# A change to a kernel

A Trainium2 kernel in Tile for eight cores. Each change is traced through the code before it is run; then its result is given, and at the end why.

## The inputs

From the reference program:

~~~python
kernel_name = 'mk_hybrid_d1_jaxref_r4_0f8b5d'
~~~

The reference program's inputs, by name, type and shape, before any split over the cores:

~~~text
L0_attn_a_x: bfloat16 [1, 2048, 512]
L0_attn_a_q_kernel: bfloat16 [512, 512]
L0_attn_a_k_kernel: bfloat16 [512, 128]
L0_attn_a_v_kernel: bfloat16 [512, 128]
L0_attn_a_out_kernel: bfloat16 [512, 512]
L0_attn_b_W_in: bfloat16 [512, 2096]
L0_attn_b_conv_w: bfloat16 [1056, 4]
L0_attn_b_conv_b: bfloat16 [1056]
L0_attn_b_A_log: bfloat16 [16]
L0_attn_b_D_skip: bfloat16 [16]
L0_attn_b_dt_bias: bfloat16 [16]
L0_attn_b_norm_w: bfloat16 [1024]
L0_attn_b_W_out: bfloat16 [1024, 512]
L0_ffn_gate_w: bfloat16 [1408, 512]
L0_ffn_up_w: bfloat16 [1408, 512]
L0_ffn_down_w: bfloat16 [512, 1408]
L0_ffn_gate_s: bfloat16 [1408]
L0_ffn_up_s: bfloat16 [1408]
L0_ffn_down_s: bfloat16 [512]
~~~

## The kernel

This version passes the check below. Parts that the changes do not touch are left out, as marked.

~~~python
import numpy as np
import concourse.bass as bass
from concourse import mybir
BF = mybir.dt.bfloat16
F32 = mybir.dt.float32
I32 = mybir.dt.int32
AF = mybir.ActivationFunctionType
ALU = mybir.AluOpType
AX = mybir.AxisListType
ALLCORES = ("core_a", "core_b", "hbm")
GRP = [list(range(8))]
NI = 11
def input_shard_spec():
    return {"L0_attn_a_x": (None, ALLCORES, None)}
def _tables():
    import ml_dtypes
    p = np.arange(128)
    ident = np.eye(128)
    t1 = (p[:, None] > p[None, :]).astype(np.float32)
    t2 = (p[:, None] <= p[None, :]).astype(np.float32)
    bd = ((p[:, None] // 16) == (np.arange(512)[None, :] // 64)).astype(np.float32)
    ones = np.ones((128, 128))
# ... lines 23 to 29 left out
    rope = np.concatenate([cos, sin], 1).astype(ml_dtypes.bfloat16)
# ... lines 31 to 38 left out
def kernel(tc, ins, outs):
    nc = tc.nc
    V, S, T, G = nc.vector, nc.scalar, nc.tensor, nc.gpsimd
# ... lines 42 to 49 left out
    with ExitStack() as es:
        P = es.enter_context(tc.sbuf_pool(name="pp", bufs=1))
        W = es.enter_context(tc.sbuf_pool(name="ww", bufs=2))
        def pt(shape, dt, name):
            return P.tile(shape, dt, name=name)
        def wt(shape, dt, name, bufs=None):
            return W.tile(shape, dt, name=name, tag=name, **({} if bufs is None else {"bufs": bufs}))
        P0P = tc.sbuf_pool(name="p0s", bufs=1)
        P0 = P0P.__enter__()
        def w0(shape, dt, name):
            return P0.tile(shape, dt, name=name, tag=name, bufs=2)
        def p0t(shape, dt, name):
            return P0.tile(shape, dt, name=name)
# ... lines 63 to 68 left out
        nc.scalar.dma_start(out=cst[:], in_=const_d[:, :])
        ident = cst[:, 0:128]
        T1 = cst[:, 128:256]
        T2 = cst[:, 256:384]
        ones = cst[:, 384:512]
        bdm = cst[:, 512:1024]
        wqkv = p0t([128, 4, 768], BF, "wqkv")
        nc.sync.dma_start(out=wqkv[:, :, 512:640], in_=ins["L0_attn_a_k_kernel"].rearrange("(k p) n -> p k n", p=128))
        nc.scalar.dma_start(out=wqkv[:, :, 640:768], in_=ins["L0_attn_a_v_kernel"].rearrange("(k p) n -> p k n", p=128))
        rope = pt([128, 2, 64], BF, "rope")
        nc.sync.dma_start(out=rope[:], in_=rope_d[bass.ds(pid * 256, 256), :].rearrange("(n p) c -> p n c", p=128))
        nc.sync.dma_start(out=wqkv[:, :, 0:512], in_=ins["L0_attn_a_q_kernel"].rearrange("(k p) n -> p k n", p=128))
        gw = p0t([128, 2, 512], BF, "gw")
        uw = p0t([128, 2, 512], BF, "uw")
        dw = p0t([128, 2, 4, 128], BF, "dw")
        gs = pt([128, 2], BF, "gs")
        us = pt([128, 2], BF, "us")
        dsc = pt([128, 4], BF, "dsc")
        wo = pt([128, 4, 512], BF, "wo")
        win = pt([128, 4, 2096], BF, "win")
        wout = pt([128, 8, 512], BF, "wout")
        tab = pt([128, 72], F32, "tab")
        cw = pt([128, 8, 4], BF, "cw")
        cwB = pt([128, 4], BF, "cwB")
        cwC = pt([128, 4], BF, "cwC")
        cbr = pt([1, 1056], BF, "cbr")
        dtb = pt([1, 16], BF, "dtb")
        alog = pt([128, 16], BF, "alog")
        dsk = pt([128, 8], BF, "dsk")
        nw = pt([128, 8], BF, "nw")
        with nc.allow_non_contiguous_dma(reason="small parameter loads"):
            for a in range(2):
                o = pid * 128 + 384 * a
                nc.sync.dma_start(out=gw[:, a, :], in_=ins["L0_ffn_gate_w"][bass.ds(o, 128), :])
                nc.sync.dma_start(out=uw[:, a, :], in_=ins["L0_ffn_up_w"][bass.ds(o, 128), :])
                nc.sync.dma_start(out=dw[:, a], in_=ins["L0_ffn_down_w"].rearrange("(k p) i -> p k i", p=128)[:, :, bass.ds(o, 128)])
                nc.sync.dma_start(out=gs[:, a : a + 1], in_=ins["L0_ffn_gate_s"].rearrange("(p o) -> p o", o=1)[bass.ds(o, 128), :])
                nc.sync.dma_start(out=us[:, a : a + 1], in_=ins["L0_ffn_up_s"].rearrange("(p o) -> p o", o=1)[bass.ds(o, 128), :])
            nc.sync.dma_start(out=dsc[:], in_=ins["L0_ffn_down_s"].rearrange("(n p) -> p n", p=128))
            nc.sync.dma_start(out=tab[:], in_=tab_d[bass.ds(pid * 128, 128), :])
            nc.sync.dma_start(out=cw[:], in_=ins["L0_attn_b_conv_w"][0:1024, :].rearrange("(k p) w -> p k w", p=128))
            for h in range(8):
                nc.sync.dma_start(out=cwB[16 * h : 16 * h + 16, :], in_=ins["L0_attn_b_conv_w"][1024:1040, :])
                nc.sync.dma_start(out=cwC[16 * h : 16 * h + 16, :], in_=ins["L0_attn_b_conv_w"][1040:1056, :])
            nc.sync.dma_start(out=cbr[:], in_=ins["L0_attn_b_conv_b"].rearrange("(o c) -> o c", o=1))
            nc.sync.dma_start(out=dtb[:], in_=ins["L0_attn_b_dt_bias"].rearrange("(o c) -> o c", o=1))
            nc.sync.dma_start(
                out=alog[:], in_=ins["L0_attn_b_A_log"].rearrange("(o c) -> o c", o=1).to_broadcast([128, 16])
            )
            for e in range(2):
                nc.sync.dma_start(
                    out=dsk[64 * e : 64 * e + 64, :],
                    in_=ins["L0_attn_b_D_skip"].rearrange("(k e) -> e k", e=2)[e : e + 1, :].to_broadcast([64, 8]),
                )
            nc.sync.dma_start(out=nw[:], in_=ins["L0_attn_b_norm_w"].rearrange("(k p) -> p k", p=128))
        eps = pt([128, 2], F32, "eps")
        V.memset(eps[:, 0:1], 1e-5)
        V.memset(eps[:, 1:2], 1e-6)
        def rsq_act(var, n, scale, eps_col, name):
            l = wt([128, n], F32, name + "_l")
            S.activation(l[:], var, AF.Ln, bias=eps[:, eps_col : eps_col + 1], scale=scale)
            r = wt([128, n], F32, name + "_r")
            S.activation(r[:], l[:], AF.Exp, scale=-0.5)
            return r
        def rsq_newton(var, eps_v, name):
            v = wt([128, 1], F32, name + "_v")
            V.tensor_scalar(v[:], var, eps_v, None, op0=ALU.add)
# ... lines 136 to 141 left out
            for it in range(3):
# ... lines 143 to 146 left out
                y = y2
            return y
        def layernorm_T(src, dst, bank, fast=False):
            st = wt([128, 6], F32, "bst")
            V.bn_stats(st[:], src)
            mv = wt([128, 2], F32, "bmv")
            V.bn_aggr(mv[:], st[:])
            if fast:
                r = rsq_act(mv[:, 1:2], 1, 1.0, 0, "lnr")
            else:
                r = rsq_newton(mv[:, 1:2], 1e-5, "lnn")
            xn = wt([128, 512], BF, "xn")
            V.tensor_scalar(xn[:], src, mv[:, 0:1], r[:], op0=ALU.subtract, op1=ALU.mult)
            tp = bank(BF)
            for k in range(4):
                T.transpose(tp[:, 128 * k : 128 * k + 128], xn[:, 128 * k : 128 * k + 128], ident)
            V.tensor_copy(dst, tp[:, 0:512].rearrange("p (k t) -> p k t", k=4))
        def rsq(var, scale, eps_col, name):
            return rsq_act(var, 1, scale, eps_col, name)
        KVW = 256 + 2 * 136
        send = p0t([128, KVW], BF, "send")
        vsend = send[:, 256:KVW].rearrange("p (c g d) -> p c g d", c=2, g=4)
        V.memset(send[:, 256:KVW], 1.0)
        kv = pt([128, 8, KVW], BF, "kv")
        qT = pt([128, 2, 2, 4, 128], BF, "qT")
        PS = tc.psum_pool(name="p0", bufs=1)
        ps0 = PS.__enter__()
        def p0bank(dt=F32):
            return ps0.tile([128, 512] if dt == F32 else [128, 1024], dt, name="b0" if dt == F32 else "b016", tag="b0", bufs=3)
        xnT1 = p0t([128, 2, 4, 128], BF, "xnT1")
        pk = ps0.tile([128, 2, 256], F32, name="pk")
        pq = [ps0.tile([128, 512], F32, name=f"pq{h}") for h in range(2)]
        for h in range(2):
            layernorm_T(xt[:, h, :], xnT1[:, h], p0bank, fast=True)
            for k in range(4):
                T.matmul(pk[:, h, :], lhsT=xnT1[:, h, k, :], rhs=wqkv[:, k, 512:768], start=(k == 0), stop=(k == 3))
        ssk = pt([128, 2], F32, "ssk")
        ssq = pt([128, 2], F32, "ssq")
        def rope_apply(src, r, h, nh, nm):
            b = w0([128, nh, 2, 16], BF, "b" + nm)
            V.tensor_copy(b[:].rearrange("p a b c -> p (a b c)"), src)
            rr = w0([128, 64], BF, "rr" + nm)
            V.tensor_scalar(rr[:], rope[:, h, :], r, None, op0=ALU.mult)
            a = w0([128, nh, 32], BF, "a" + nm)
            bb = w0([128, nh, 2, 16], BF, "bb" + nm)
            V.tensor_tensor(a[:], b[:].rearrange("p a b c -> p a (b c)"), rr[:, 0:32].unsqueeze(1).to_broadcast([128, nh, 32]), op=ALU.mult)
            for e in range(2):
                sb = rr[:, 32 + 16 * e : 48 + 16 * e].unsqueeze(1).to_broadcast([128, nh, 16])
                V.tensor_tensor(bb[:, :, e, :], b[:, :, 1 - e, :], sb, op=ALU.mult)
            return a, bb
        for h in range(2):
            sq = w0([128, 128], BF, "sqk")
            S.activation(sq[:], pk[:, h, 0:128], AF.Square, accum_out=ssk[:, h : h + 1])
        rk = rsq_act(ssk[:], 2, 1.0 / 128, 1, "rmsk")
        pkt = p0bank()
        for h in range(2):
            a, bb = rope_apply(pk[:, h, 0:128], rk[:, h : h + 1], h, 4, "k")
            f = w0([128, 128], BF, "fk")
            V.tensor_tensor(f[:], a[:].rearrange("p a b -> p (a b)"), bb[:].rearrange("p a b c -> p (a b c)"), op=ALU.add)
            S.activation(vsend[:, h, :, 0:32], pk[:, h, 128:256].rearrange("p (g d) -> p g d", g=4), AF.Copy)
            for u in range(2):
                T.matmul(
                    pkt[64 * h : 64 * h + 64, 128 * u : 128 * u + 128],
                    lhsT=f[:, 64 * u : 64 * u + 64],
                    rhs=ident,
                    start=True,
                    stop=True,
                    tile_position=(0, 64 * h),
                    skip_group_check=True,
                )
        V.tensor_copy(send[:, 0:256], pkt[:, 0:256])
        with tc.collective(replica_groups=GRP, shared_outs=[kv[:]], sems=1) as cc:
            (rs,) = cc.sems
            inc = cc.remote_dma_broadcast_einops(kv[:], send[:], remote_sem=rs, repeat="R p c -> S p R c")
            cc.wait_inc(rs, inc, acquire=[kv[:]])
        with nc.allow_non_contiguous_dma(reason="weight loads"):
            for w_, src in (
                (wo, ins["L0_attn_a_out_kernel"].rearrange("(k p) n -> p k n", p=128)),
                (win, ins["L0_attn_b_W_in"].rearrange("(k p) n -> p k n", p=128)),
                (wout, ins["L0_attn_b_W_out"].rearrange("(k p) n -> p k n", p=128)),
            ):
                G.tensor_copy(w_[0:1, 0, 0:1], kv[0:1, 0, 0:1])
                nc.sync.dma_start(out=w_[:], in_=src)
        for h in range(2):
            for k in range(4):
                T.matmul(pq[h][:], lhsT=xnT1[:, h, k, :], rhs=wqkv[:, k, 0:512], start=(k == 0), stop=(k == 3))
        for h in range(2):
            sq = w0([128, 512], BF, "sqq")
            S.activation(sq[:], pq[h][:], AF.Square, accum_out=ssq[:, h : h + 1])
        rq = rsq_act(ssq[:], 2, 1.0 / 512, 1, "rmsq")
        for h in range(2):
            a, bb = rope_apply(pq[h][:], rq[:, h : h + 1], h, 16, "q")
            f = w0([128, 2, 4, 2, 32], BF, "fq")
            for u in range(2):
                V.tensor_tensor(
                    f[:, u].rearrange("p j e d -> p e j d"),
                    a[:].rearrange("p (u e j) d -> p u e j d", u=2, e=2)[:, u],
                    bb[:].rearrange("p (u e j) b c -> p u e j (b c)", u=2, e=2)[:, u],
                    op=ALU.add,
                )
            for u in range(2):
                pt_ = p0bank()
                for j in range(4):
                    for c in range(2):
                        T.matmul(
                            pt_[64 * c : 64 * c + 64, 128 * j : 128 * j + 128],
                            lhsT=f[:, u, j].rearrange("p e d -> p (e d)"),
                            rhs=ident,
                            start=True,
                            stop=True,
                            tile_position=(0, 64 * c),
                            skip_group_check=True,
                        )
                V.tensor_copy(qT[:, h, u].rearrange("p j t -> p (j t)"), pt_[:])
        f32s = pt([128, 64], F32, "f32s")
        def f32copy(off, src, n):
            V.tensor_copy(f32s[:, off : off + n], src)
            return f32s[:, off : off + n]
        gsf = f32copy(0, gs[:], 2)
        usf = f32copy(2, us[:], 2)
        dsf = f32copy(4, dsc[:], 4)
        wsend = p0t([128, 2, 3, 512], BF, "wsend")
        WA = [pt([128, 8, 3, 512], BF, f"WA{a}") for a in range(2)]
        for a in range(2):
            V.tensor_scalar(gw[:, a, :], gw[:, a, :], gsf[:, a : a + 1], None, op0=ALU.mult)
            V.tensor_scalar(uw[:, a, :], uw[:, a, :], usf[:, a : a + 1], None, op0=ALU.mult)
            for k in range(4):
                V.tensor_scalar(dw[:, a, k, :], dw[:, a, k, :], dsf[:, k : k + 1], None, op0=ALU.mult)
            tp = p0bank(BF)
            for k in range(4):
                T.transpose(tp[:, 128 * k : 128 * k + 128], gw[:, a, 128 * k : 128 * k + 128], ident)
                T.transpose(tp[:, 512 + 128 * k : 640 + 128 * k], uw[:, a, 128 * k : 128 * k + 128], ident)
            V.tensor_copy(wsend[:, a, 0:2, :].rearrange("p n c -> p (n c)"), tp[:])
            tp = p0bank(BF)
            for k in range(4):
                T.transpose(tp[:, 128 * k : 128 * k + 128], dw[:, a, k, :], ident)
            V.tensor_copy(wsend[:, a, 2, :], tp[:, 0:512])
        for a in range(2):
            with tc.collective(replica_groups=GRP, shared_outs=[WA[a][:]], sems=1) as cc:
                (rs,) = cc.sems
                ov = WA[a][:].rearrange("p r n c -> p r (n c)")
                inc = cc.remote_dma_broadcast_einops(ov, wsend[:, a].rearrange("p n c -> p (n c)"), remote_sem=rs, repeat="R p c -> S p R c")
                cc.wait_inc(rs, inc, acquire=[WA[a][:]])
        PS.__exit__(None, None, None)
        P0P.__exit__(None, None, None)
        LATE = es.enter_context(tc.sbuf_pool(name="late", bufs=1, reuse_waits="tile"))
        def lt_(shape, dt, name):
            return LATE.tile(shape, dt, name=name)
        def unit(n):
            return (0, n) if n < 8 else (1, n - 3)
        def gT(k, n):
            a, r = unit(n)
            return WA[a][:, r, 0, 128 * k : 128 * k + 128]
        def uT(k, n):
            a, r = unit(n)
            return WA[a][:, r, 1, 128 * k : 128 * k + 128]
        def dT(n):
            a, r = unit(n)
            return WA[a][:, r, 2, :]
        PSA = tc.psum_pool(name="pa", bufs=1)
        pa = PSA.__enter__()
        def mbank(dt=F32):
            if dt == F32:
                return pa.tile([128, 512], F32, name="mb", tag="mb")
            return pa.tile([128, 1024], BF, name="mb16", tag="mb")
        encT = pt([128, 2, 4, 128], BF, "encT")
        SC = float(1.0 / np.sqrt(np.float32(32.0)))
        def attention(h):
            def scores(u, r):
                sp = [pa.tile([128, 2, 512], F32, name="sp", tag="sp", bufs=3) for _ in range(2)]
                for c in range(2):
                    for e in range(2):
                        o = 64 * c + 32 * e
                        T.matmul(
                            sp[c][:, e, :],
                            lhsT=kv[o : o + 32, r, 128 * u : 128 * u + 128],
                            rhs=qT[o : o + 32, h, u].rearrange("p j t -> p (j t)"),
                            start=True,
                            stop=True,
                            tile_position=(o, 0),
                        )
                return sp
            steps = [(u, r) for u in range(2) for r in range(8)]
            nxt = scores(*steps[0])
            for i, (u, r) in enumerate(steps):
                sp = nxt
                if r == 0:
                    acc = pa.tile([128, 8, 34], F32, name="acc", tag="acc")
                prs = []
                for c in range(2):
                    pr = wt([128, 2, 512], BF, "pr", bufs=4)
                    S.activation(pr[:], sp[c][:], AF.Exp, scale=SC)
                    prs.append(pr)
                if i + 1 < len(steps):
                    nxt = scores(*steps[i + 1])
                for c in range(2):
                    for e in range(2):
                        for j in range(4):
                            o = 256 + 136 * c + 34 * (2 * u + e)
                            T.matmul(
                                acc[:, 4 * e + j, 0:33],
                                lhsT=prs[c][:, e, 128 * j : 128 * j + 128],
                                rhs=kv[:, r, o : o + 33],
                                start=(r == 0 and c == 0 and e == 0 and j == 0),
                                stop=(r == 7 and c == 1 and e == 1 and j == 3),
                                skip_group_check=True,
                            )
                if r == 7:
                    rcp = wt([128, 8], F32, "rcp")
                    V.reciprocal(rcp[:], acc[:, :, 32])
                    enc = wt([128, 8, 32], BF, "enc")
                    V.tensor_tensor(enc[:], acc[:, :, 0:32], rcp[:].unsqueeze(2).to_broadcast([128, 8, 32]), op=ALU.mult)
                    tp = mbank(BF)
                    ev = enc[:].rearrange("p a b -> p (a b)")
                    for e in range(2):
                        T.transpose(tp[:, 128 * e : 128 * e + 128], ev[:, 128 * e : 128 * e + 128], ident)
                    V.tensor_copy(encT[:, h, 2 * u : 2 * u + 2, :], tp[:, 0:256].rearrange("p (e t) -> p e t", e=2))
                yield
        A = pt([128, 16], F32, "A")
        winBC = pt([128, 4, 2, 8, 16], BF, "winBC")
        cbBC = pt([1, 2, 8, 16], BF, "cbBC")
        one_r = pt([1, 256], BF, "one_r")
        diag = lt_([128, 8, 4, 128], BF, "diag")
        diagB = lt_([128, 4, 128], BF, "diagB")
        diagC = lt_([128, 4, 128], BF, "diagC")
        diagD = lt_([128, 8, 128], BF, "diagD")
        zs = lt_([128, 8, 256], BF, "zs")
        xpre = lt_([128, 10, 259], BF, "xpre")
        cwf = pt([128, 40], F32, "cwf")
        def weights_b():
            V.memset(one_r[:], 1.0)
            for m in range(2):
                o = 2048 + 16 * m
                V.tensor_copy(winBC[:, :, m], win[:, :, o : o + 16].unsqueeze(2).to_broadcast([128, 4, 8, 16]))
                o = 1024 + 16 * m
                V.tensor_copy(cbBC[:, m], cbr[:, o : o + 16].unsqueeze(1).to_broadcast([1, 8, 16]))
            yield
            V.tensor_copy(cwf[:, 0:32], cw[:].rearrange("p k w -> p (k w)"))
            V.tensor_copy(cwf[:, 32:36], cwB[:])
            V.tensor_copy(cwf[:, 36:40], cwC[:])
            for k in range(8):
                for w in range(4):
                    V.tensor_scalar(diag[:, k, w, :], ident, cwf[:, 4 * k + w : 4 * k + w + 1], None, op0=ALU.mult)
                yield
            for w in range(4):
                V.tensor_scalar(diagB[:, w, :], ident, cwf[:, 32 + w : 33 + w], None, op0=ALU.mult)
                V.tensor_scalar(diagC[:, w, :], ident, cwf[:, 36 + w : 37 + w], None, op0=ALU.mult)
            dskf = f32copy(26, dsk[:], 8)
            nwf = f32copy(34, nw[:], 8)
            yield
            for k in range(8):
                V.tensor_scalar(diagD[:, k, :], ident, dskf[:, k : k + 1], None, op0=ALU.mult)
                V.tensor_scalar(wout[:, k, :], wout[:, k, :], nwf[:, k : k + 1], None, op0=ALU.mult)
                yield
            al = wt([128, 16], F32, "al")
            V.tensor_scalar(al[:], alog[:], 87.0, None, op0=ALU.min)
            ae = wt([128, 16], F32, "ae")
            S.activation(ae[:], al[:], AF.Exp)
            V.tensor_scalar(A[:], ae[:], -1.0, None, op0=ALU.mult)
            yield
        x1 = pt([128, 2, 512], F32, "x1")
        x2 = pt([128, 2, 512], F32, "x2")
        x3 = x1
        xn3T = pt([128, 4, 259], BF, "xn3T")
        def ffn(xin, h, xout, bank, tanh=False, fast=False):
            xT = wt([128, 4, 128], BF, "fxT")
            layernorm_T(xin, xT[:], bank, fast=fast)
            yield
            hid = wt([128, NI, 128], BF, "hid")
            sg = wt([128, NI, 128], BF, "sg")
            for n0 in range(0, NI, 4):
                n1 = min(NI, n0 + 4)
                w = (n1 - n0) * 128
                pg = bank()
                for n in range(n0, n1):
                    o = 128 * (n - n0)
                    for k in range(4):
                        T.matmul(pg[:, o : o + 128], lhsT=gT(k, n), rhs=xT[:, k, :], start=(k == 0), stop=(k == 3))
                    if tanh:
                        yield
                sgv = sg[:, n0:n1, :].rearrange("p n t -> p (n t)")
                if tanh:
                    gb = wt([128, 512], BF, "gb", bufs=1)
                    V.tensor_copy(gb[:, 0:w], pg[:, 0:w])
                    th = wt([128, 512], BF, "th", bufs=1)
                    S.activation(th[:, 0:w], gb[:, 0:w], AF.Tanh, scale=0.5)
                    hg_ = wt([128, 512], BF, "hgt", bufs=1)
                    V.tensor_scalar(hg_[:, 0:w], th[:, 0:w], 0.5, 0.5, op0=ALU.mult, op1=ALU.add)
                    V.tensor_tensor(sgv, hg_[:, 0:w], gb[:, 0:w], op=ALU.mult)
                else:
                    S.activation(sgv, pg[:, 0:w], AF.Silu)
                pu = bank()
                for n in range(n0, n1):
                    o = 128 * (n - n0)
                    for k in range(4):
                        T.matmul(pu[:, o : o + 128], lhsT=uT(k, n), rhs=xT[:, k, :], start=(k == 0), stop=(k == 3))
                    if tanh:
                        yield
                V.tensor_tensor(hid[:, n0:n1, :].rearrange("p n t -> p (n t)"), sgv, pu[:, 0:w], op=ALU.mult)
                yield
            po = bank()
            for n in range(NI):
                T.matmul(po[:], lhsT=hid[:, n, :], rhs=dT(n), start=(n == 0), stop=(n == NI - 1))
                if tanh and n % 3 == 2:
                    yield
            V.tensor_tensor(xout, xin, po[:], op=ALU.add)
            yield
        def chain1(h, bank, tanh=False):
            po = bank()
            for j in range(4):
                T.matmul(po[:], lhsT=encT[:, h, j, :], rhs=wo[:, j, :], start=(j == 0), stop=(j == 3))
            V.tensor_tensor(x1[:, h, :], xt[:, h, :], po[:], op=ALU.add)
            yield
            yield from ffn(x1[:, h, :], h, x2[:, h, :], bank, tanh=tanh)
            layernorm_T(x2[:, h, :], xn3T[:, :, 3 + 128 * h : 131 + 128 * h], bank)
            yield
        def inproj(h, bank):
            c0 = 3 + 128 * h
            for q in range(2):
                pz = bank()
                for m in range(4):
                    n = 4 * q + m
                    for k in range(4):
                        T.matmul(pz[:, 128 * m : 128 * m + 128], lhsT=win[:, k, 128 * n : 128 * n + 128], rhs=xn3T[:, k, c0 : c0 + 128], start=(k == 0), stop=(k == 3))
                S.activation(zs[:, 4 * q : 4 * q + 4, 128 * h : 128 * h + 128], pz[:].rearrange("p (m t) -> p m t", m=4), AF.Silu)
                yield
            for q in range(3):
                px = bank()
                ms = range(4) if q < 2 else range(2)
                for m in ms:
                    for k in range(4):
                        if q < 2:
                            o = 1024 + 128 * (4 * q + m)
                            lt = win[:, k, o : o + 128]
                        else:
                            lt = winBC[:, k, m].rearrange("p a b -> p (a b)")
                        T.matmul(px[:, 128 * m : 128 * m + 128], lhsT=lt, rhs=xn3T[:, k, c0 : c0 + 128], start=(k == 0), stop=(k == 3))
                nm = len(ms)
                V.tensor_copy(xpre[:, 4 * q : 4 * q + nm, c0 : c0 + 128], px[:, 0 : 128 * nm].rearrange("p (m t) -> p m t", m=nm))
                yield
        def run(gen):
            for _ in gen:
                pass
        def interleave(main, side, ratio):
            acc = 0.0
            done = False
            for _ in main:
                acc += ratio
                while acc >= 1.0 and not done:
                    acc -= 1.0
                    try:
                        next(side)
                    except StopIteration:
                        done = True
            run(side)
        interleave(attention(0), weights_b(), 1.2)
        side = chain1(0, mbank, tanh=True)
        interleave(attention(1), side, 3.0)
        PSA.__exit__(None, None, None)
        PSB = tc.psum_pool(name="pb", bufs=8)
        pb = PSB.__enter__()
        def bank(dt=F32):
            if dt == F32:
                return pb.tile([128, 512], F32, name="xb", tag="xb")
            return pb.tile([128, 1024], BF, name="xb16", tag="xb")
        run(chain1(1, bank))
        run(inproj(0, bank))
        hs = pt([128, 4, 3], BF, "hs")
        V.tensor_copy(hs[:], xn3T[:, :, 256:259])
        hg = pt([128, 9, 12], BF, "hg")
        V.memset(hg[:, 0, :], 0.0)
        with tc.collective(replica_groups=GRP, shared_outs=[hg[:, 1:9, :]], sems=1) as cc:
            (rs,) = cc.sems
            inc = cc.remote_dma_broadcast_einops(hg[:, 1:9, :], hs[:].rearrange("p k t -> p (k t)"), remote_sem=rs, repeat="R p c -> S p R c")
            cc.wait_inc(rs, inc, acquire=[hg[:, 1:9, :]])
        run(inproj(1, bank))
        halo = pt([128, 12], BF, "halo")
        V.tensor_copy(halo[:], hg[:, bass.ds(pid, 1), :].rearrange("p a c -> p (a c)"))
        ph = bank()
        for m in range(10):
            for k in range(4):
                if m < 8:
                    o = 1024 + 128 * m
                    lt = win[:, k, o : o + 128]
                else:
                    lt = winBC[:, k, m - 8].rearrange("p a b -> p (a b)")
                T.matmul(ph[:, 4 * m : 4 * m + 3], lhsT=lt, rhs=halo[:, 3 * k : 3 * k + 3], start=(k == 0), stop=(k == 3))
        V.tensor_copy(xpre[:, :, 0:3], ph[:, 0:40].rearrange("p (m f) -> p m f", m=10)[:, :, 0:3])
        xs = lt_([128, 10, 256], BF, "xs")
        for m in range(10):
            if m % 2 == 0:
                pc = bank()
            o = 256 * (m % 2)
            for w in range(4):
                dg = diag[:, m, w, :] if m < 8 else (diagB if m == 8 else diagC)[:, w, :]
                T.matmul(pc[:, o : o + 256], lhsT=dg, rhs=xpre[:, m, w : w + 256], start=(w == 0), stop=False)
            if m < 8:
                cb = cbr[0:1, 128 * m : 128 * m + 128]
            else:
                cb = cbBC[:, m - 8].rearrange("p a b -> p (a b)")
# ... lines 547 to 561 left out
        for c in range(2):
# ... lines 563 to 612 left out
            for q in range(4):
# ... lines 614 to 618 left out
                L = wt([128, 4, 128], BF, "L")
# ... lines 620 to 627 left out
        with tc.collective(replica_groups=GRP, shared_outs=[sg_all[:]], sems=1) as cc:
            (rs,) = cc.sems
            inc = cc.remote_dma_broadcast_einops(sg_all[:], ssend[:], remote_sem=rs, repeat="R p c -> S p R c")
            cc.wait_inc(rs, inc, acquire=[sg_all[:]])
        tk = sg_all[:, :, 128:132].bitcast(F32)
        wj = pt([128, 2, 8], F32, "wj")
# ... lines 634 to 641 left out
        H = pt([128, 2, 2, 64], F32, "H")
# ... lines 643 to 689 left out
        for c in range(2):
            run(ffn(x3[:, c, :], c, osend[:, c, :], bank, fast=False))
            with tc.collective(replica_groups=GRP, shared_outs=[gath[:, :, c, :]], sems=1) as cc:
                (rs,) = cc.sems
                inc = cc.remote_dma_broadcast_einops(gath[:, :, c, :], osend[:, c, :], remote_sem=rs, repeat="R p c -> S p R c")
                cc.wait_inc(rs, inc, acquire=[gath[:, :, c, :]])
            for q in range(2):
                nc.sync.dma_start(
# ... lines 698 to 702 left out
~~~

## The check

Each version is built for the chip and then run in the instruction-level simulator with its race detector on. The run must end, and the outputs must be finite and agree with the reference within bounds. A version can fail by a data race, a semaphore race, a deadlock, NaN or inf, wrong values, a read of memory that it has not written, or a refusal by the build. The simulator fills memory that was never written with NaN and refuses most reads of bytes that still belong to an earlier tile. Tile gives a tile its slot at its first write; tiles of one tag take their slots in the order in which the code first writes them, while other ready work may be reordered; a deadlock over slots is found when the kernel is built. The race detector takes semaphore waits and drains, with what follows from them, as order. Queue order serves between TensorE's matmuls and transposes, except in the row-tile case below; on another engine it does not order a compute instruction's write after an earlier compute instruction's read, whatever the distance. It also counts as data races, when nothing orders them, two engines on one PSUM bank and 32-partition quadrant, reads included; two matmuls from different row tiles of one tiling mode into one bank and quadrant; and two Pool instructions in which different Q7 cores both read or both write the same 16 partitions, the cores being counted from each operand's start partition. A wait on an engine's compute instruction covers its earlier compute instructions. Most reads of SBUF or PSUM bytes last written under another tensor's name are refused, padding included.

## Change 1, to the kernel above

~~~diff
--- before.py
+++ after.py
@@ -78,9 +78,13 @@
         rope = pt([128, 2, 64], BF, "rope")
         nc.sync.dma_start(out=rope[:], in_=rope_d[bass.ds(pid * 256, 256), :].rearrange("(n p) c -> p n c", p=128))
         nc.sync.dma_start(out=wqkv[:, :, 0:512], in_=ins["L0_attn_a_q_kernel"].rearrange("(k p) n -> p k n", p=128))
-        gw = p0t([128, 2, 512], BF, "gw")
-        uw = p0t([128, 2, 512], BF, "uw")
-        dw = p0t([128, 2, 4, 128], BF, "dw")
+        x1 = pt([128, 2, 512], F32, "x1")
+        x2 = pt([128, 2, 512], F32, "x2")
+        x1b = x1[:].bitcast(BF)
+        x2b = x2[:].bitcast(BF)
+        gw = x1b[:, 0].rearrange("p (a c) -> p a c", a=2)
+        uw = x1b[:, 1].rearrange("p (a c) -> p a c", a=2)
+        dw = x2b[:, 0].rearrange("p (a k c) -> p a k c", a=2, k=4)
         gs = pt([128, 2], BF, "gs")
         us = pt([128, 2], BF, "us")
         dsc = pt([128, 4], BF, "dsc")
@@ -184,7 +188,7 @@
         ssq = pt([128, 2], F32, "ssq")
         def rope_apply(src, r, h, nh, nm):
             b = w0([128, nh, 2, 16], BF, "b" + nm)
-            V.tensor_copy(b[:].rearrange("p a b c -> p (a b c)"), src)
+            S.activation(b[:].rearrange("p a b c -> p (a b c)"), src, AF.Copy)
             rr = w0([128, 64], BF, "rr" + nm)
             V.tensor_scalar(rr[:], rope[:, h, :], r, None, op0=ALU.mult)
             a = w0([128, nh, 32], BF, "a" + nm)
@@ -199,15 +203,23 @@
             S.activation(sq[:], pk[:, h, 0:128], AF.Square, accum_out=ssk[:, h : h + 1])
         rk = rsq_act(ssk[:], 2, 1.0 / 128, 1, "rmsk")
         pkt = p0bank()
+        kb = P0.tile([128, 2, 4, 2, 16], BF, name="kb")
+        V.tensor_copy(kb[:].rearrange("p h g b c -> p h (g b c)"), pk[:, :, 0:128])
+        kr = P0.tile([128, 2, 64], BF, name="kr")
+        V.tensor_tensor(kr[:], rope[:], rk[:].unsqueeze(2).to_broadcast([128, 2, 64]), op=ALU.mult)
+        ka = P0.tile([128, 2, 4, 32], BF, name="ka")
+        kbb = P0.tile([128, 2, 4, 2, 16], BF, name="kbb")
+        V.tensor_tensor(ka[:], kb[:].rearrange("p h g b c -> p h g (b c)"), kr[:, :, 0:32].unsqueeze(2).to_broadcast([128, 2, 4, 32]), op=ALU.mult)
+        for e in range(2):
+            V.tensor_tensor(kbb[:, :, :, e, :], kb[:, :, :, 1 - e, :], kr[:, :, 32 + 16 * e : 48 + 16 * e].unsqueeze(2).to_broadcast([128, 2, 4, 16]), op=ALU.mult)
+        kf = P0.tile([128, 2, 128], BF, name="kf")
+        V.tensor_tensor(kf[:].rearrange("p h c -> p (h c)"), ka[:].rearrange("p h g d -> p (h g d)"), kbb[:].rearrange("p h g b c -> p (h g b c)"), op=ALU.add)
         for h in range(2):
-            a, bb = rope_apply(pk[:, h, 0:128], rk[:, h : h + 1], h, 4, "k")
-            f = w0([128, 128], BF, "fk")
-            V.tensor_tensor(f[:], a[:].rearrange("p a b -> p (a b)"), bb[:].rearrange("p a b c -> p (a b c)"), op=ALU.add)
             S.activation(vsend[:, h, :, 0:32], pk[:, h, 128:256].rearrange("p (g d) -> p g d", g=4), AF.Copy)
             for u in range(2):
                 T.matmul(
                     pkt[64 * h : 64 * h + 64, 128 * u : 128 * u + 128],
-                    lhsT=f[:, 64 * u : 64 * u + 64],
+                    lhsT=kf[:, h, 64 * u : 64 * u + 64],
                     rhs=ident,
                     start=True,
                     stop=True,
@@ -262,36 +274,40 @@
         def f32copy(off, src, n):
             V.tensor_copy(f32s[:, off : off + n], src)
             return f32s[:, off : off + n]
-        gsf = f32copy(0, gs[:], 2)
-        usf = f32copy(2, us[:], 2)
-        dsf = f32copy(4, dsc[:], 4)
-        wsend = p0t([128, 2, 3, 512], BF, "wsend")
-        WA = [pt([128, 8, 3, 512], BF, f"WA{a}") for a in range(2)]
-        for a in range(2):
-            V.tensor_scalar(gw[:, a, :], gw[:, a, :], gsf[:, a : a + 1], None, op0=ALU.mult)
-            V.tensor_scalar(uw[:, a, :], uw[:, a, :], usf[:, a : a + 1], None, op0=ALU.mult)
-            for k in range(4):
-                V.tensor_scalar(dw[:, a, k, :], dw[:, a, k, :], dsf[:, k : k + 1], None, op0=ALU.mult)
-            tp = p0bank(BF)
-            for k in range(4):
-                T.transpose(tp[:, 128 * k : 128 * k + 128], gw[:, a, 128 * k : 128 * k + 128], ident)
-                T.transpose(tp[:, 512 + 128 * k : 640 + 128 * k], uw[:, a, 128 * k : 128 * k + 128], ident)
-            V.tensor_copy(wsend[:, a, 0:2, :].rearrange("p n c -> p (n c)"), tp[:])
-            tp = p0bank(BF)
-            for k in range(4):
-                T.transpose(tp[:, 128 * k : 128 * k + 128], dw[:, a, k, :], ident)
-            V.tensor_copy(wsend[:, a, 2, :], tp[:, 0:512])
-        for a in range(2):
-            with tc.collective(replica_groups=GRP, shared_outs=[WA[a][:]], sems=1) as cc:
-                (rs,) = cc.sems
-                ov = WA[a][:].rearrange("p r n c -> p r (n c)")
-                inc = cc.remote_dma_broadcast_einops(ov, wsend[:, a].rearrange("p n c -> p (n c)"), remote_sem=rs, repeat="R p c -> S p R c")
-                cc.wait_inc(rs, inc, acquire=[WA[a][:]])
         PS.__exit__(None, None, None)
         P0P.__exit__(None, None, None)
         LATE = es.enter_context(tc.sbuf_pool(name="late", bufs=1, reuse_waits="tile"))
         def lt_(shape, dt, name):
             return LATE.tile(shape, dt, name=name)
+        diag = lt_([128, 8, 4, 128], BF, "diag")
+        wsend = diag[:].rearrange("p k w t -> p (k w t)")[:, 0:3072].rearrange("p (a n c) -> p a n c", a=2, n=3)
+        WA = [pt([128, 8, 3, 512], BF, f"WA{a}") for a in range(2)]
+        def weights():
+            gsf = f32copy(0, gs[:], 2)
+            usf = f32copy(2, us[:], 2)
+            dsf = f32copy(4, dsc[:], 4)
+            for a in range(2):
+                V.tensor_scalar(gw[:, a, :], gw[:, a, :], gsf[:, a : a + 1], None, op0=ALU.mult)
+                V.tensor_scalar(uw[:, a, :], uw[:, a, :], usf[:, a : a + 1], None, op0=ALU.mult)
+                for k in range(4):
+                    V.tensor_scalar(dw[:, a, k, :], dw[:, a, k, :], dsf[:, k : k + 1], None, op0=ALU.mult)
+                yield
+                tp = mbank(BF)
+                for k in range(4):
+                    T.transpose(tp[:, 128 * k : 128 * k + 128], gw[:, a, 128 * k : 128 * k + 128], ident)
+                    T.transpose(tp[:, 512 + 128 * k : 640 + 128 * k], uw[:, a, 128 * k : 128 * k + 128], ident)
+                V.tensor_copy(wsend[:, a, 0:2, :].rearrange("p n c -> p (n c)"), tp[:])
+                yield
+                tp = mbank(BF)
+                for k in range(4):
+                    T.transpose(tp[:, 128 * k : 128 * k + 128], dw[:, a, k, :], ident)
+                V.tensor_copy(wsend[:, a, 2, :], tp[:, 0:512])
+                yield
+                with tc.collective(replica_groups=GRP, shared_outs=[WA[a][:]], sems=1) as cc:
+                    (rs,) = cc.sems
+                    ov = WA[a][:].rearrange("p r n c -> p r (n c)")
+                    inc = cc.remote_dma_broadcast_einops(ov, wsend[:, a].rearrange("p n c -> p (n c)"), remote_sem=rs, repeat="R p c -> S p R c")
+                    cc.wait_inc(rs, inc, acquire=[WA[a][:]])
         def unit(n):
             return (0, n) if n < 8 else (1, n - 3)
         def gT(k, n):
@@ -311,6 +327,7 @@
             return pa.tile([128, 1024], BF, name="mb16", tag="mb")
         encT = pt([128, 2, 4, 128], BF, "encT")
         SC = float(1.0 / np.sqrt(np.float32(32.0)))
+        pending = []
         def attention(h):
             def scores(u, r):
                 sp = [pa.tile([128, 2, 512], F32, name="sp", tag="sp", bufs=3) for _ in range(2)]
@@ -356,17 +373,18 @@
                     V.reciprocal(rcp[:], acc[:, :, 32])
                     enc = wt([128, 8, 32], BF, "enc")
                     V.tensor_tensor(enc[:], acc[:, :, 0:32], rcp[:].unsqueeze(2).to_broadcast([128, 8, 32]), op=ALU.mult)
-                    tp = mbank(BF)
-                    ev = enc[:].rearrange("p a b -> p (a b)")
-                    for e in range(2):
-                        T.transpose(tp[:, 128 * e : 128 * e + 128], ev[:, 128 * e : 128 * e + 128], ident)
-                    V.tensor_copy(encT[:, h, 2 * u : 2 * u + 2, :], tp[:, 0:256].rearrange("p (e t) -> p e t", e=2))
+                    def finish(enc=enc, u=u):
+                        tp = mbank(BF)
+                        ev = enc[:].rearrange("p a b -> p (a b)")
+                        for e in range(2):
+                            T.transpose(tp[:, 128 * e : 128 * e + 128], ev[:, 128 * e : 128 * e + 128], ident)
+                        V.tensor_copy(encT[:, h, 2 * u : 2 * u + 2, :], tp[:, 0:256].rearrange("p (e t) -> p e t", e=2))
+                    pending.append(finish)
                 yield
         A = pt([128, 16], F32, "A")
         winBC = pt([128, 4, 2, 8, 16], BF, "winBC")
         cbBC = pt([1, 2, 8, 16], BF, "cbBC")
         one_r = pt([1, 256], BF, "one_r")
-        diag = lt_([128, 8, 4, 128], BF, "diag")
         diagB = lt_([128, 4, 128], BF, "diagB")
         diagC = lt_([128, 4, 128], BF, "diagC")
         diagD = lt_([128, 8, 128], BF, "diagD")
@@ -377,62 +395,64 @@
             V.memset(one_r[:], 1.0)
             for m in range(2):
                 o = 2048 + 16 * m
-                V.tensor_copy(winBC[:, :, m], win[:, :, o : o + 16].unsqueeze(2).to_broadcast([128, 4, 8, 16]))
+                G.tensor_copy(winBC[:, :, m], win[:, :, o : o + 16].unsqueeze(2).to_broadcast([128, 4, 8, 16]))
                 o = 1024 + 16 * m
-                V.tensor_copy(cbBC[:, m], cbr[:, o : o + 16].unsqueeze(1).to_broadcast([1, 8, 16]))
+                G.tensor_copy(cbBC[:, m], cbr[:, o : o + 16].unsqueeze(1).to_broadcast([1, 8, 16]))
             yield
-            V.tensor_copy(cwf[:, 0:32], cw[:].rearrange("p k w -> p (k w)"))
-            V.tensor_copy(cwf[:, 32:36], cwB[:])
-            V.tensor_copy(cwf[:, 36:40], cwC[:])
+            G.tensor_copy(cwf[:, 0:32], cw[:].rearrange("p k w -> p (k w)"))
+            G.tensor_copy(cwf[:, 32:36], cwB[:])
+            G.tensor_copy(cwf[:, 36:40], cwC[:])
             for k in range(8):
                 for w in range(4):
-                    V.tensor_scalar(diag[:, k, w, :], ident, cwf[:, 4 * k + w : 4 * k + w + 1], None, op0=ALU.mult)
+                    G.tensor_scalar(diag[:, k, w, :], ident, cwf[:, 4 * k + w : 4 * k + w + 1], None, op0=ALU.mult)
                 yield
             for w in range(4):
-                V.tensor_scalar(diagB[:, w, :], ident, cwf[:, 32 + w : 33 + w], None, op0=ALU.mult)
-                V.tensor_scalar(diagC[:, w, :], ident, cwf[:, 36 + w : 37 + w], None, op0=ALU.mult)
-            dskf = f32copy(26, dsk[:], 8)
-            nwf = f32copy(34, nw[:], 8)
+                G.tensor_scalar(diagB[:, w, :], ident, cwf[:, 32 + w : 33 + w], None, op0=ALU.mult)
+                G.tensor_scalar(diagC[:, w, :], ident, cwf[:, 36 + w : 37 + w], None, op0=ALU.mult)
+            G.tensor_copy(f32s[:, 26:34], dsk[:])
+            G.tensor_copy(f32s[:, 34:42], nw[:])
+            dskf, nwf = f32s[:, 26:34], f32s[:, 34:42]
             yield
             for k in range(8):
-                V.tensor_scalar(diagD[:, k, :], ident, dskf[:, k : k + 1], None, op0=ALU.mult)
-                V.tensor_scalar(wout[:, k, :], wout[:, k, :], nwf[:, k : k + 1], None, op0=ALU.mult)
+                G.tensor_scalar(diagD[:, k, :], ident, dskf[:, k : k + 1], None, op0=ALU.mult)
+                G.tensor_scalar(wout[:, k, :], wout[:, k, :], nwf[:, k : k + 1], None, op0=ALU.mult)
                 yield
             al = wt([128, 16], F32, "al")
-            V.tensor_scalar(al[:], alog[:], 87.0, None, op0=ALU.min)
+            G.tensor_scalar(al[:], alog[:], 87.0, None, op0=ALU.min)
             ae = wt([128, 16], F32, "ae")
             S.activation(ae[:], al[:], AF.Exp)
-            V.tensor_scalar(A[:], ae[:], -1.0, None, op0=ALU.mult)
+            G.tensor_scalar(A[:], ae[:], -1.0, None, op0=ALU.mult)
             yield
-        x1 = pt([128, 2, 512], F32, "x1")
-        x2 = pt([128, 2, 512], F32, "x2")
         x3 = x1
         xn3T = pt([128, 4, 259], BF, "xn3T")
         def ffn(xin, h, xout, bank, tanh=False, fast=False):
             xT = wt([128, 4, 128], BF, "fxT")
             layernorm_T(xin, xT[:], bank, fast=fast)
             yield
+            if tanh:
+                yield
+                yield
             hid = wt([128, NI, 128], BF, "hid")
             sg = wt([128, NI, 128], BF, "sg")
-            for n0 in range(0, NI, 4):
-                n1 = min(NI, n0 + 4)
+            step = 2 if tanh else 4
+            for n0 in range(0, NI, step):
+                n1 = min(NI, n0 + step)
                 w = (n1 - n0) * 128
                 pg = bank()
                 for n in range(n0, n1):
                     o = 128 * (n - n0)
                     for k in range(4):
                         T.matmul(pg[:, o : o + 128], lhsT=gT(k, n), rhs=xT[:, k, :], start=(k == 0), stop=(k == 3))
-                    if tanh:
-                        yield
                 sgv = sg[:, n0:n1, :].rearrange("p n t -> p (n t)")
                 if tanh:
-                    gb = wt([128, 512], BF, "gb", bufs=1)
+                    gb = wt([128, 256], BF, "gb")
                     V.tensor_copy(gb[:, 0:w], pg[:, 0:w])
-                    th = wt([128, 512], BF, "th", bufs=1)
+                    th = wt([128, 256], BF, "th")
                     S.activation(th[:, 0:w], gb[:, 0:w], AF.Tanh, scale=0.5)
-                    hg_ = wt([128, 512], BF, "hgt", bufs=1)
+                    hg_ = wt([128, 256], BF, "hgt")
                     V.tensor_scalar(hg_[:, 0:w], th[:, 0:w], 0.5, 0.5, op0=ALU.mult, op1=ALU.add)
                     V.tensor_tensor(sgv, hg_[:, 0:w], gb[:, 0:w], op=ALU.mult)
+                    yield
                 else:
                     S.activation(sgv, pg[:, 0:w], AF.Silu)
                 pu = bank()
@@ -440,15 +460,13 @@
                     o = 128 * (n - n0)
                     for k in range(4):
                         T.matmul(pu[:, o : o + 128], lhsT=uT(k, n), rhs=xT[:, k, :], start=(k == 0), stop=(k == 3))
-                    if tanh:
-                        yield
                 V.tensor_tensor(hid[:, n0:n1, :].rearrange("p n t -> p (n t)"), sgv, pu[:, 0:w], op=ALU.mult)
                 yield
             po = bank()
             for n in range(NI):
                 T.matmul(po[:], lhsT=hid[:, n, :], rhs=dT(n), start=(n == 0), stop=(n == NI - 1))
                 if tanh and n % 3 == 2:
-                    yield
+                    yield True
             V.tensor_tensor(xout, xin, po[:], op=ALU.add)
             yield
         def chain1(h, bank, tanh=False):
@@ -487,21 +505,23 @@
         def run(gen):
             for _ in gen:
                 pass
-        def interleave(main, side, ratio):
-            acc = 0.0
-            done = False
-            for _ in main:
-                acc += ratio
-                while acc >= 1.0 and not done:
-                    acc -= 1.0
-                    try:
-                        next(side)
-                    except StopIteration:
-                        done = True
-            run(side)
-        interleave(attention(0), weights_b(), 1.2)
-        side = chain1(0, mbank, tanh=True)
-        interleave(attention(1), side, 3.0)
+        def interleave(main, side, start):
+            holding = False
+            for i, _ in enumerate(main):
+                if not holding:
+                    while pending:
+                        pending.pop(0)()
+                if i >= start:
+                    holding = bool(next(side, False))
+            while holding:
+                holding = bool(next(side, False))
+            while pending:
+                pending.pop(0)()
+            return side
+        with tc.manual_schedule(engines={mybir.EngineType.PE}):
+            run(interleave(attention(0), weights(), 0))
+            run(weights_b())
+            run(interleave(attention(1), chain1(0, mbank, tanh=True), 1))
         PSA.__exit__(None, None, None)
         PSB = tc.psum_pool(name="pb", bufs=8)
         pb = PSB.__enter__()
~~~

### Trace

1. Hunks in order.
- `gw`, `uw`, `dw` become bf16 views of `x1`, `x2`, which are created earlier.
- `rope_apply` evacuates `src` on ScalarE.
- The k path is batched over h into `kb`, `kr`, `ka`, `kbb`, `kf`.
- Weight preparation and the WA collectives become the generator `weights()`. It runs after PS and P0 close, uses `mbank` (tag "mb", bufs=1), and has `wsend` as a view of `diag`.
- The encT transposes are deferred through `pending`.
- `weights_b` moves to GpSimd.
- `ffn` with tanh uses blocks of 2 and yields fewer times, with `yield True` inside the po group.
- `interleave` is rewritten, and the region is put under `manual_schedule` for PE.

2. Views in x1 and x2. `x1[:].bitcast(BF)` is [128,2,1024]. `x1b[:, 0]` is [128,1024], split into a=2, c=512: the old `gw` shape. `x2b[:, 0]` gives 2·4·128 = 1024. Do the two loads fill what is read? For a=0,1 the DMAs write `gw[:, a, :]`, `uw[:, a, :]` and `dw[:, a]`, which covers everything, under the names x1 and x2. `x2[:, 1]` stays unwritten until chain1(1) writes it through ffn's `xout`, ahead of `layernorm_T(x2[:, h, :]`.

3. When are those bytes overwritten? `V.tensor_tensor(x1[:, h, :], ...)` with h=0 in chain1(0) kills gw, and h=1 in chain1(1) kills uw. Ffn's `xout` kills dw. All come in code after `run(interleave(attention(0), weights(), 0))`, so the transposes reading the views are earlier accessors of the same tile, and Tile's write-after-read tracking orders them. The old later definitions of x1 and x2 are removed, and `x3 = x1` still resolves.

4. The k path. `kb` as [128,2,128] takes `pk[:, :, 0:128]`, the same shape. `kr` = rope [128,2,64] times rk broadcast along dim 2: the earlier `rope[:, h, :]` times `rk[:, h]`, with the same bf16 rounding. `ka` needs kr with h step 64, g step 0, and 32 at step 1: three free dims. Is that legal for tensor_tensor? The Trainium skill's page on DVE scalar operands gives that layout three 3-D patterns, and partitions are held apart from the element steps. The `kbb` operands are also [2,4,16], three dims. Mixed bf16 and fp32 inputs are already used in `hid`'s product with `pu`.
For e=0, kbb takes half 1 of kb times kr[32:48]; for e=1, half 0 times kr[48:64]. Both match `rope_apply`. `kf[:, h, 64u:64u+64]` equals the former f.

5. PSUM around that path. pk is 2·256·4 = 2048 B, one bank. Readers are the ScalarE squares, the VectorE kb copy and the ScalarE vsend copies. The kb copy does not depend on rk, so could it meet the squares in the bank? Tile serialises two engines on a bank within one tensor, reads included, so an edge exists. For q, `pq[h]` is now read by ScalarE only, for Square and Copy; the output b is in SBUF, which is legal.

6. `wsend`. diag has 8·4·128 = 4096 columns; 3072 split as 2·3·512. For each a, `wsend[:, a, 0:2]` and `wsend[:, a, 2]` are both written before the send reads 1536 columns, all under the name diag. diag sits in LATE, whose bytes belonged to P0. Its first write waits for the releases of those tiles, such as wqkv's pq matmuls, all of which precede in code.
Then `G.tensor_scalar(diag[:, k, w, :], ...)` overwrites the send source. Does anything hold it until the remote DMA has read? The DMA is an accessor of diag, declared in the collective, and weights_b is emitted after both collectives, so Tile has a read-to-write edge. How a collective reports its local send completion is not printed; the former `wsend` and `send` in P0 gave up their bytes to LATE under the same tracking.

7. The weights generator against attention(0). i=0: scale a=0. i=1: gw/uw transposes and copy. i=2: dw transposes and copy. i=3: collective 0, then scale a=1. i=4, 5: transposes. i=6: collective 1 and the end; later `next(side, False)` gives False. Every yield comes before tp is taken or after the V copy out of it, so no mb tile is open at a switch. `mbank` is defined before the generator runs.

8. Pending. At i=7 (u=0, r=7) `finish` is appended before the yield, and the body runs it at once since `holding` is False; i=15 does likewise. The defaults bind enc and u, while h is attention's own. So encT[:, 0] is complete in code before chain1(0) reads it.

9. chain1(0) from i=1 to 15 gets 15 nexts. Yields: 1 after x1; 3 for layernorm and the extra two; 12 for six blocks (n0 = 0,2,..,10, the last w=128). That is 16, so `yield True` is first met in `run(side)` after the loop, where nothing pending is left. Could a `finish` fall between pg's matmuls and their reader? The mid-block yield follows `V.tensor_copy(gb...)`, pg's only reader, so no. gb, th and hgt at 256 columns hold w ≤ 256.

10. Fixed PE order with slots. PSA holds sp 3·2 banks, acc 1, mb 1: eight. scores(0) takes slots 0,1; scores(1) takes slot 2, then slot 0 after exp of step 0's c=0. That exp needs only scores(0), earlier on PE. The acc matmuls of step 0 follow with pr slots 0,1 of 4. At step 8 acc waits for enc of u=0, whose matmuls are earlier in PE order. The finish transposes wait for V only. Middle of weights: the second tp waits for the copy of the first. Last trip, chain1: gT waits for WA, which every core sends after transposes earlier in its own PE order. No later PE instruction is needed by an earlier one, across cores either.

11. weights_b on GpSimd. Operands, among them winBC, cbBC, cwf, diag, f32s, wout, al, A, are all in SBUF, none in PSUM. All start at partition 0, so each core k touches the same 16 partitions in each instruction; neither stale cross-core reads nor shared-partition conflicts arise. f32s columns 26..42 are apart from V's 0..8. winBC's source has dims 4, 8 (step 0), 16: three. The scalars are fp32 [128,1]. ScalarE reads al after a Pool write and Pool reads ae after; Tile supplies those semaphores. Consumers of diag, winBC and A come later in code.

12. Space: P0 loses 12 KiB and gains about 2.3 KiB of k tiles less the old k ones; x1 and x2 stay in P. No growth of note. How `manual_schedule` treats a collective inside it is not shown by printed lines.

13. Weighing: no fault was reached. The riskiest new access is GpSimd overwriting diag after `remote_dma_broadcast_einops` reads `wsend`. It is closed by `run(weights_b())` following `run(interleave(attention(0), weights(), 0))` on the same tracked tile. The forecast is that the version should pass, with residual doubt on the collectives inside the manual region.

Verdict before the run: it passes the check (chance of passing: 80 in 100).

### Result

The version passed the check.

## Why change 1 passed

A near version deadlocked:

~~~text
concourse.bass_interp.DeadlockException: Deadlock detected!
Tile mb16_1223 (needed by I-1224, InstMatmult from kernel.py::378) is waiting for a slot of tag 'mb' of pool 'pa' (bufs=1); all of that tag's slots are held by mb_1188.
If the tiles on a line above must be live at the same time, raise bufs= for their tag or give some of them another tag.
Core 0, ins I-1225, InstMatmult from kernel.py::378 deadlocked waiting for instruction I-1224, InstMatmult from kernel.py::378 to start in instruction I-1225
Core 0, ins I-1226, InstTensorCopy from kernel.py::379 deadlocked waiting for instruction I-1225, InstMatmult from kernel.py::378 to complete in instruction I-1226
[cut]
~~~

From that version to this one (the hunks that bear on the fault; one other is left out):

~~~diff
--- before.py
+++ after.py
@@ -373,9 +374,11 @@
                     enc = wt([128, 8, 32], BF, "enc")
                     V.tensor_tensor(enc[:], acc[:, :, 0:32], rcp[:].unsqueeze(2).to_broadcast([128, 8, 32]), op=ALU.mult)
-                    tp = mbank(BF)
-                    ev = enc[:].rearrange("p a b -> p (a b)")
-                    for e in range(2):
-                        T.transpose(tp[:, 128 * e : 128 * e + 128], ev[:, 128 * e : 128 * e + 128], ident)
-                    V.tensor_copy(encT[:, h, 2 * u : 2 * u + 2, :], tp[:, 0:256].rearrange("p (e t) -> p e t", e=2))
+                    def finish(enc=enc, u=u):
+                        tp = mbank(BF)
+                        ev = enc[:].rearrange("p a b -> p (a b)")
+                        for e in range(2):
+                            T.transpose(tp[:, 128 * e : 128 * e + 128], ev[:, 128 * e : 128 * e + 128], ident)
+                        V.tensor_copy(encT[:, h, 2 * u : 2 * u + 2, :], tp[:, 0:256].rearrange("p (e t) -> p e t", e=2))
+                    pending.append(finish)
                 yield
         A = pt([128, 16], F32, "A")
@@ -427,8 +430,12 @@
             layernorm_T(xin, xT[:], bank, fast=fast)
             yield
+            if tanh:
+                yield
+                yield
             hid = wt([128, NI, 128], BF, "hid")
             sg = wt([128, NI, 128], BF, "sg")
-            for n0 in range(0, NI, 4):
-                n1 = min(NI, n0 + 4)
+            step = 2 if tanh else 4
+            for n0 in range(0, NI, step):
+                n1 = min(NI, n0 + step)
                 w = (n1 - n0) * 128
                 pg = bank()
@@ -437,15 +444,14 @@
                     for k in range(4):
                         T.matmul(pg[:, o : o + 128], lhsT=gT(k, n), rhs=xT[:, k, :], start=(k == 0), stop=(k == 3))
-                    if tanh:
-                        yield
                 sgv = sg[:, n0:n1, :].rearrange("p n t -> p (n t)")
                 if tanh:
-                    gb = wt([128, 512], BF, "gb", bufs=1)
+                    gb = wt([128, 256], BF, "gb")
                     V.tensor_copy(gb[:, 0:w], pg[:, 0:w])
-                    th = wt([128, 512], BF, "th", bufs=1)
+                    th = wt([128, 256], BF, "th")
                     S.activation(th[:, 0:w], gb[:, 0:w], AF.Tanh, scale=0.5)
-                    hg_ = wt([128, 512], BF, "hgt", bufs=1)
+                    hg_ = wt([128, 256], BF, "hgt")
                     V.tensor_scalar(hg_[:, 0:w], th[:, 0:w], 0.5, 0.5, op0=ALU.mult, op1=ALU.add)
                     V.tensor_tensor(sgv, hg_[:, 0:w], gb[:, 0:w], op=ALU.mult)
+                    yield
                 else:
                     S.activation(sgv, pg[:, 0:w], AF.Silu)
@@ -455,6 +461,4 @@
                     for k in range(4):
                         T.matmul(pu[:, o : o + 128], lhsT=uT(k, n), rhs=xT[:, k, :], start=(k == 0), stop=(k == 3))
-                    if tanh:
-                        yield
                 V.tensor_tensor(hid[:, n0:n1, :].rearrange("p n t -> p (n t)"), sgv, pu[:, 0:w], op=ALU.mult)
                 yield
@@ -463,5 +467,5 @@
                 T.matmul(po[:], lhsT=hid[:, n, :], rhs=dT(n), start=(n == 0), stop=(n == NI - 1))
                 if tanh and n % 3 == 2:
-                    yield
+                    yield True
             V.tensor_tensor(xout, xin, po[:], op=ALU.add)
             yield
@@ -502,20 +506,21 @@
             for _ in gen:
                 pass
-        def interleave(main, side, ratio):
-            acc = 0.0
-            done = False
-            for _ in main:
-                acc += ratio
-                while acc >= 1.0 and not done:
-                    acc -= 1.0
-                    try:
-                        next(side)
-                    except StopIteration:
-                        done = True
-            run(side)
+        def interleave(main, side, start):
+            holding = False
+            for i, _ in enumerate(main):
+                if not holding:
+                    while pending:
+                        pending.pop(0)()
+                if i >= start:
+                    holding = bool(next(side, False))
+            while holding:
+                holding = bool(next(side, False))
+            while pending:
+                pending.pop(0)()
+            return side
         with tc.manual_schedule(engines={mybir.EngineType.PE}):
-            interleave(attention(0), weights(), 1.0)
+            run(interleave(attention(0), weights(), 0))
             run(weights_b())
-            interleave(attention(1), chain1(0, mbank, tanh=True), 1.0)
+            run(interleave(attention(1), chain1(0, mbank, tanh=True), 1))
         PSA.__exit__(None, None, None)
         PSB = tc.psum_pool(name="pb", bufs=8)
~~~

The easiest place to break is tag `mb`, which has one slot in pool `pa`, while `manual_schedule` covers PE. The rule, from the message and the code: if PE's order is the code's order, a transpose needing that slot must not stand before the remaining matmuls of the tile that holds it.

The near version broke this. `chain1` yielded after each `n` inside `pg` and `pu`. By step 7 of `attention(1)` it had been advanced seven times: one yield after `x1`, one after the layernorm, four in `pg`, one in `pu`. So `pu` was open with one of its four `n` done when `tp = mbank(BF)` was written. Line 378 of the near version is the `T.transpose` in `attention`, so `mb16_1223` is the transposes' tile. `mb_1188` bears the name that `mbank` gives its F32 tiles, and it is that `pu`: from `pu` to `tp` the code makes 4 matmuls, 4 tiles and exps for `pr`, 6 tiles and matmuls in `scores`, 16 matmuls into `acc`, 4 tiles and instructions for `rcp` and `enc`, and `tp` itself, which is 35, the distance from 1188 to 1223. The remaining `pu` matmuls stood behind the waiting transpose.

Here those yields are gone. The mid-block yield follows `V.tensor_copy(gb[:, 0:w], pg[:, 0:w])`, and `pu` is read before its yield. Each `finish` therefore meets a slot with no matmul still owed. `yield True` guards `po`, but only 15 advances happen inside the loop, and the first `yield True` is the 17th yield, so that guard is not exercised there.

The earlier passing kernel had the same yields, but no `manual_schedule` in its printed lines; the remaining matmuls were likely free to go ahead of the transposes.

On a chip. No chip run of this version is shown, and a pass in the simulator leaves that open.

The trace in hindsight. The forecast was right. Steps 9 and 10 decided it: the mid-block yield follows "`V.tensor_copy(gb...)`, pg's only reader", and the recount of 1 + 3 + 12 = 16 yields against 15 advances holds. Step 13 named the overwrite of `diag` as riskiest, whereas the near run broke at the `mb` slot, which the trace had closed. Step 6 rested on a guess that the send counts as a tracked read of `diag`; the lines shown declare only `WA` in `shared_outs`. The run raises no fault there and none over collectives inside the manual region, which settles both for the simulator only.

To carry over. When generators are interleaved under a fixed PE order and share a one-slot PSUM tag, list which tile is open at each yield, and check that the other generator asks for no slot of that tag while matmuls into the open tile are still to come.
